# A change to a kernel

A Trainium2 kernel in raw Bass. Each change is traced through the code before it is run; then its result is given, and at the end why.

## The inputs

From the reference program:

~~~python
kernel_name = 'mk_adj_resnorm_d2_adj_r2_73db6b'
~~~

The reference program's inputs, by name, type and shape:

~~~text
x: float32 [8, 1024, 256]
adj: float32 [1024, 1024]
L0_gnn_Wq: float32 [256, 256]
L0_gnn_Wk: float32 [256, 256]
L0_gnn_Wv: float32 [256, 256]
L1_gnn_Wq: float32 [256, 256]
L1_gnn_bq: float32 [256]
L1_gnn_Wk: float32 [256, 256]
L1_gnn_bk: float32 [256]
L1_gnn_Wv: float32 [256, 256]
L1_gnn_bv: float32 [256]
L1_gnn_Wo: float32 [256, 256]
L1_gnn_bo: float32 [256]
~~~

## The kernel

This version passes the check below. Parts that the changes do not touch are left out, as marked.

~~~python
from contextlib import ExitStack
import numpy as np
import concourse.bass as bass
from concourse import mybir
ALU = mybir.AluOpType
ACT = mybir.ActivationFunctionType
F32 = mybir.dt.float32
F32R = mybir.dt.float32r
B, N, D, H = 8, 1024, 256, 8
HD = D // H
P = 128
C = D // P
T = N // P
HALF = 512
TH = HALF // P
HPG = P // HD
HG = H // HPG
GQ = 256
QT = GQ // P
UPG = QT * HPG
GROUPS = HG * (N // GQ)
UNITS = GROUPS * UPG
MASK = 1.0e9
EPS = 1e-5
QSCALE = -1.0 / float(np.sqrt(np.float32(HD)))
RING = 6
SUMS, COLS = 6, 7
WO_BANK = (COLS, COLS, 1, SUMS)
TURN_AT = 6
NRING = 3
ADJ = 4
def job_list():
    jobs = [(("xT", c, q), "dve") for q in range(2) for c in range(C)]
    jobs += [(("G", 0, m), "dve") for m in range(C)]
    jobs += [(("v0", p), "dve") for p in range(T // 2)]
    jobs += [(("rel", 0, m), "dve") for m in range(T)]
    jobs += [(("G", 1, m), "dve") for m in range(C)]
    jobs += [(("out", 0, t), "dve") for t in range(TH)]
    jobs += [(("rel", 1, m), "dve") for m in range(TURN_AT)]
    jobs += [(("x1T", 0, c), "dve") for c in range(C)]
    jobs += [(("rel", 1, m), "dve") for m in range(TURN_AT, T)]
    jobs += [(("qk", 0, w), "act") for w in range(2)]
    jobs += [(("out", 1, t), "dve") for t in range(TH)]
    jobs += [(("qk", 0, 2), "act"), (("v1", 0, 0), "dve")]
    jobs += [(("x1T", 1, c), "dve") for c in range(C)]
    jobs += [(("v1", 0, 1), "dve")]
    jobs += [(("qk", 1, w), "act") for w in range(2)]
    jobs += [(("v1", 1, p), "dve") for p in range(TH // 2)]
    jobs += [(("qk", h, w), "act") for h, w in ((1, 2), (0, 3), (1, 3))]
    return jobs
JOBS = job_list()
CUT = [name for name, _ in JOBS if name[0] in ("xT", "G", "v0", "rel", "x1T")]
QK_ORDER = [name[1:] for name, _ in JOBS if name[0] == "qk"]
INDEX = {name: i for i, (name, _) in enumerate(JOBS)}
DRAINS = {e: sum(1 for _, x in JOBS if x == e) for e in ("act", "dve")}
FIRST_BANK = (4 - (len(JOBS) - 2)) % RING
def bank(name):
    return (INDEX[name] + FIRST_BANK) % RING
def filled(name):
    return INDEX[name] + 1
def drained(name):
    i = INDEX[name]
    e = JOBS[i][1]
    return e, sum(1 for _, x in JOBS[:i + 1] if x == e)
def cut_high(name):
    return CUT.index(name) + 1
def act_copies_second(u):
    g, r = divmod(u, UPG)
    return r == 3 or (g >= 6 and r == 2)
def out_bank(g):
    return SUMS if g < GROUPS - 1 else 0
def unit(u):
    g, r = divmod(u, UPG)
    hg, qp = divmod(g, N // GQ)
    qi, j = divmod(r, HPG)
    return g, hg, qp * GQ, qi, j
def build(nc, x, adj, wq0, wk0, wv0, wq1, bq1, wk1, bk1, wv1, bv1, wo1, bo1, out):
    with ExitStack() as ctx:
        def sb(name, shape, dt=F32):
            return ctx.enter_context(nc.sbuf_tensor(name, shape, dt))
        def sem(name):
            return ctx.enter_context(nc.semaphore(name))
        PS = ctx.enter_context(nc.psum_tensor("PS", [P, 8, HALF], F32))
        def overlay(size, *sets):
            found = []
            for one in sets:
                with ExitStack() as place:
                    for name, shape, dt in one:
                        found.append(place.enter_context(nc.sbuf_tensor(name, shape, dt)))
            sb(sets[0][0][0] + "_place", [P, size])
            return found
# ... lines 92 to 100 left out
        ident = sb("ident", [P, P])
        ones = sb("ones", [P, HD])
        pick = sb("pick", [P, 1])
        mhalf = sb("mhalf", [P, T])
# ... lines 105 to 107 left out
        x1 = sb("x1", [P, T, D])
        qhi = QO = sb("QO", [P, HG, N])
        qlo = sb("qlo", [P, HG, N])
        k0 = sb("k0", [P, 2, N])
        QS = sb("QS", [P, 2, HPG, GQ])
        KS0 = sb("KS0", [P, HPG, N])
        vs, v0h = overlay(T * D, [("vs", [P, T, D], F32)], [("v0h", [P, T, D], F32R)])
        KS1, adjr, sq, rf = overlay(
            HPG * N,
            [("KS1", [P, HPG, N], F32)],
            [("adjr", [P, ADJ, HALF], F32),
             ("sq", [P, 2, HALF], F32),
             ("rf", [P, 2, HALF], F32)])
        pt, nr, rel, xT, v0l, k1, G, x1Ta, _, x1Tb = overlay(
            2 * HPG * T * GQ + NRING * N,
            [("pt", [P, 2, HPG, T, GQ], F32), ("nr", [P, NRING, N], F32)],
            [("rel", [P, 2, T, HALF], F32R),
             ("xT", [P, 2, C, N], F32R),
# ... lines 126 to 129 left out
            [("before_x1Tb", [P, 2 * T * HALF], F32), ("x1Tb", [P, 2, C, HALF], F32R)])
        stats = sb("stats", [P, T, 6])
        nsq = sb("nsq", [P, T])
        rnorm = sb("rnorm", [P, T])
        mv = sb("mv", [P, T, 2])
        rstd = sb("rstd", [P, T])
        shift = sb("shift", [P, T])
        least = sb("least", [P, UNITS])
        rowsum = sb("rowsum", [P, UNITS])
        rrow = sb("rrow", [P, UPG])
        v0 = (v0h, v0l)
        x1T = ((x1Ta[:], x1Tal[:]), (x1Tb[:, 0], x1Tb[:, 1]))
        sums = QO[:, HG - 1, HALF:N]
        rexp = k0[:, 0, 0:QT * P].rearrange("p (q j d) -> p q j d", q=QT, j=HPG)
        rT = k0[:, 1, 0:GQ]
        w0, w1in = [pt[:, 0, k, 0:6].rearrange("p (w c) d -> p w c d", c=C) for k in range(2)]
        passed = sem("passed")
        w0_in = sem("w0_in")
        w1_in = sem("w1_in")
        wo_in = sem("wo_in")
        mask_in = [sem(f"mask_in{k}") for k in range(2)]
        consts = sem("consts")
        setup_pe = sem("setup_pe")
        setup_high = sem("setup_high")
        setup_dve = sem("setup_dve")
        w1_high = sem("w1_high")
        w1_low = sem("w1_low")
        bias_ready = sem("bias_ready")
        mask_ready = sem("mask_ready")
        x_in = sem("x_in")
        adj_in = [sem(f"adj_in{k}") for k in range(ADJ)]
        bank_filled = sem("bank_filled")
        high = sem("high")
        act_drained = sem("act_drained")
        dve_drained = sem("dve_drained")
        rel_cut = sem("rel_cut")
# ... lines 166 to 170 left out
        rnorm_ready = sem("rnorm_ready")
        stat_step = sem("stat_step")
        var_ready = sem("var_ready")
        pool_step = sem("pool_step")
        rstd_ready = sem("rstd_ready")
        x1_ready = sem("x1_ready")
        x1b_ready = sem("x1b_ready")
        hi_ready = sem("hi_ready")
        lo_ready = sem("lo_ready")
        ks_in = [[sem(f"ks_in{g}{j}") for j in range(HPG)] for g in range(HG)]
        qs_in = [[sem(f"qs_in{g}{j}") for j in range(HPG)] for g in range(2)]
        scores = sem("scores")
        masked = sem("masked")
# ... lines 184 to 190 left out
        rT_filled = sem("rT_filled")
        rT_ready = sem("rT_ready")
        pv_done = sem("pv_done")
        o_ready = sem("o_ready")
        wo_filled = sem("wo_filled")
        wo_drained = sem("wo_drained")
        y_ready = sem("y_ready")
        out_done = sem("out_done")
        block = ctx.enter_context(nc.Block())
        xv = x.rearrange("b (t p) d -> b p t d", p=P)
        ov = out.rearrange("b (t p) d -> b p t d", p=P)
        adjv = adj.rearrange("(t p) n -> p t n", p=P)
        wview = lambda w: w.rearrange("(c p) e -> p c e", p=P)
        row = lambda v: v.rearrange("(a n) -> a n", a=1)
        K_LOADS = 16 * 2 * 4
        def alone(eng, signal, value):
            eng.wait_ge(signal, value)
            eng.sem_inc(passed, 1)
        def load_x(sp, b):
            sp.dma_start(xs[:], xv[bass.ds(b, 1)].rearrange("o p t d -> p (o t) d")).then_inc(x_in, 16)
        def load_adj(sp, i):
            h, m = divmod(i, T)
            sp.dma_start(adjr[:, i % ADJ], adjv[:, m, h * HALF:(h + 1) * HALF]).then_inc(adj_in[i % ADJ], 16)
        def load_k(sp, hg, cols, inc):
            for j in range(HPG):
                for r in range(4):
                    sp.dma_start((KS1 if hg else KS0)[r * HD:(r + 1) * HD, j, cols],
                                 (k1 if hg else k0)[j * HD:(j + 1) * HD, r % 2, cols]).then_inc(ks_in[hg][j], inc)
        def load_q(sp, g):
            _, hg, q0, _, _ = unit(g * UPG)
            for j in range(HPG):
                for r, src in enumerate((qhi, qhi, qlo, qlo)):
                    sp.dma_start(QS[r * HD:(r + 1) * HD, g % 2, j, :],
                                 src[j * HD:(j + 1) * HD, hg, q0:q0 + GQ]).then_inc(qs_in[g % 2][j], 16)
        def load_first_q(sp):
            for j in range(HPG):
                for r, src in enumerate((qhi, qhi, qlo, qlo)):
                    sp.dma_start(QS[r * HD:(r + 1) * HD, :, j, :],
                                 src[j * HD:(j + 1) * HD, 0, 0:2 * GQ].rearrange("p (g q) -> p g q", g=2)) \
                      .then_inc(qs_in[0][j], 16)
        @block.sync
        def _(sp):
            for w, src in enumerate((wq0, wk0, wv0)):
                sp.dma_start(w0[:, w], wview(src)).then_inc(w0_in, 16)
            for w, src in enumerate((wq1, wk1, wv1)):
                sp.dma_start(w1in[:, w], wview(src)).then_inc(w1_in, 16)
            for dst, src in ((bqc, bq1), (bkc, bk1)):
                for c in range(C):
                    sp.dma_start(dst[:, c:c + 1], src[c * P:(c + 1) * P].rearrange("(p a) -> p a", a=1)) \
                      .then_inc(w1_in, 16)
            load_x(sp, 0)
            for k in range(2):
                tiles = slice(k * TH, (k + 1) * TH)
                sp.dma_start(negmask[:, tiles], adjv[:, tiles]).then_inc(mask_in[k], 16)
            sp.dma_start(wo[:], wview(wo1)).then_inc(wo_in, 16)
            for dst, src in ((bvb, bv1), (bob, bo1)):
                sp.dma_start(dst[:], row(src).to_broadcast([P, D])).then_inc(wo_in, 16)
            for i in range(ADJ):
                load_adj(sp, i)
            with sp.Fori(0, B) as b:
                for i in range(ADJ, 2 * T):
                    h0, m0 = divmod(i - ADJ, T)
                    sp.wait_ge(dve_drained, 1 + b * DRAINS["dve"] + drained(("rel", h0, m0))[1])
                    load_adj(sp, i)
                first, second = slice(0, HALF), slice(HALF, N)
                sp.wait_ge(lo_ready, b * 4 * HG + 1)
                load_k(sp, 0, first, 16)
                sp.wait_ge(lo_ready, b * 4 * HG + 2)
                load_first_q(sp)
                sp.wait_ge(lo_ready, b * 4 * HG + QK_ORDER.index((1, 0)) + 1)
                load_k(sp, 0, second, 16)
                sp.wait_ge(lo_ready, (b + 1) * 4 * HG)
                load_k(sp, 1, slice(0, N), 32)
                sp.wait_ge(x1_ready, 1 + (b + 1) * T)
                load_x(sp, (b + 1) % B)
                for g in range(2, GROUPS):
                    sp.wait_ge(scores, 1 + b * UNITS + (g - 1) * UPG)
                    load_q(sp, g)
                sp.wait_ge(scores, 1 + (b + 1) * UNITS)
                for i in range(ADJ):
                    load_adj(sp, i)
                sp.wait_ge(y_ready, (b + 1) * T)
                sp.dma_start(ov[bass.ds(b, 1)].rearrange("o p t d -> p (o t) d"), x1[:]).then_inc(out_done, 16)
            sp.wait_ge(x_in, (B + 1) * 16)
            for k in range(ADJ):
                sp.wait_ge(adj_in[k], (B * (2 * T // ADJ) + 1) * 16)
            sp.wait_ge(out_done, 16 + B * 16)
        def inverse_deviation(pool, b, k, tiles, steps):
            pool.wait_ge(var_ready, b * 3 + k + 1)
            pool.tensor_tensor(rstd[:, tiles], mv[:, tiles, 1], eps[:, tiles], ALU.add).then_inc(pool_step, 1)
            pool.wait_ge(pool_step, steps + 1)
            return pool.tensor_tensor(rstd[:, tiles], rstd[:, tiles], mhalf[:, tiles], ALU.pow)
        @block.gpsimd
        def _(pool):
            pool.memset(ident[:], 0.0).then_inc(pool_step, 1)
            pool.memset(pick[:], 0.0).then_inc(pool_step, 1)
            for dst, value in ((ones, 1.0), (mhalf, -0.5), (eps, EPS), (minus, -1.0)):
                pool.memset(dst[:], value).then_inc(consts, 1)
            pool.wait_ge(pool_step, 2)
            pool.affine_select(out=ident[:], in_=ident[:], compare_op=ALU.not_equal, fill=1.0, base=0,
                               pattern=[[-1, P]], channel_multiplier=1).then_inc(consts, 1)
            for g in range(HPG):
                pool.affine_select(out=pick[:], in_=pick[:], compare_op=ALU.not_equal, fill=1.0,
                                   base=-g * HD, pattern=[[0, 1]], channel_multiplier=1).then_inc(pool_step, 1)
                pool.wait_ge(pool_step, 3 + g)
            pool.memset(rnorm[:], 0.0).then_inc(consts, 1)
            first = 2 + HPG
            per = 6
            with pool.Fori(0, B) as b:
                for h in range(2):
                    tiles = slice(h * TH, (h + 1) * TH)
                    pool.wait_ge(nsq_ready, b * 2 + h + 1)
                    pool.tensor_tensor(rnorm[:, tiles], nsq[:, tiles], mhalf[:, tiles], ALU.pow) \
                        .then_inc(rnorm_ready, 1)
                    inverse_deviation(pool, b, h, tiles, first + b * per + h).then_inc(rstd_ready, 1)
                    if h == 0:
                        alone(pool, rstd_ready, b * 2 + 1)
                        for t in range(2):
                            pool.tensor_scalar(x1[:, t], x1[:, t], mv[:, t, 0:1], rstd[:, t:t + 1],
                                               ALU.subtract, ALU.mult).then_inc(x1_ready, 1)
                pool.wait_ge(wo_in, 16 * 3)
                for h in range(2):
                    for t in range(h * TH, (h + 1) * TH):
                        if t == h * TH:
                            pool.wait_ge(bank_filled, b * len(JOBS) + filled(("x1T", h, C - 1)))
                        pool.tensor_tensor(x1[:, t], x1[:, t], bob[:], ALU.add).then_inc(x1b_ready, 1)
                for g in range(GROUPS):
                    pool.wait_ge(probs, b * UNITS + (g + 1) * UPG)
                    pool.tensor_tensor(rrow[:], rowsum[:, g * UPG:(g + 1) * UPG], minus[:], ALU.pow) \
                        .then_inc(rrow_ready, 1)
                    alone(pool, rT_filled, 1 + b * GROUPS + g)
                    alone(pool, rrow_ready, b * GROUPS + g + 1)
                    pool.tensor_copy(rexp, rrow[:].rearrange("p (q j a) -> p q j a", q=QT, a=1)
                                     .to_broadcast([P, QT, HPG, HD])).then_inc(rexp_ready, 1)
                steps = first + b * per + 2
                inverse_deviation(pool, b, 2, slice(0, T), steps).then_inc(pool_step, 1)
                pool.wait_ge(pool_step, steps + 2)
                pool.tensor_tensor(shift[:], mv[:, :, 0], rstd[:], ALU.mult).then_inc(pool_step, 1)
                pool.wait_ge(pool_step, steps + 3)
                pool.tensor_tensor(shift[:], shift[:], minus[:], ALU.mult).then_inc(pool_step, 1)
                alone(pool, pool_step, steps + 4)
                for t in range(T):
                    pool.tensor_scalar(x1[:, t], x1[:, t], rstd[:, t:t + 1], shift[:, t:t + 1],
                                       ALU.mult, ALU.add).then_inc(y_ready, 1)
        @block.tensor
        def _(pe):
            mm = nc.tensor.matmul
            for s in (pv_done, scores, rT_filled):
                pe.sem_inc(s, 1)
            def wait_drained(b, name):
                e, n = drained(name)
                pe.wait_ge(act_drained if e == "act" else dve_drained, 1 + b * DRAINS[e] + n)
            def start_job(b, name):
                i = INDEX[name]
                if i >= RING:
                    wait_drained(b, JOBS[i - RING][0])
                return PS[:, bank(name)]
            def three_passes(to, stationary, moving, first, final):
                for n, (r, k) in enumerate(((0, 0), (0, 1), (1, 0))):
                    last = mm(to, stationary(r), moving(k), start=first and n == 0, stop=final and n == 2)
                return last
            pe.wait_ge(consts, 6)
# ... lines 353 to 360 left out
            with pe.Fori(0, B) as b:
# ... lines 362 to 369 left out
                def project_g(h):
                    cols = slice(h * HALF, (h + 1) * HALF)
                    to = [start_job(b, ("G", h, m)) for m in range(C)]
                    for k in range(2):
                        if h == 0 and k == 1:
                            wait_drained(b, ("xT", C - 1, 0))
                        for m in range(C):
                            for c in range(C):
                                for r in range(2 - k):
                                    last = mm(to[m], A0[:, r, c, m * P:(m + 1) * P], xT[:, k, c, cols],
                                              start=(k == c == r == 0), stop=(k == 1 and c == C - 1))
                            if k == 1:
                                last.then_inc(bank_filled, 1)
# ... lines 383 to 395 left out
                def add_squares(h, m):
                    pe.wait_ge(squared, b * 2 * T + h * T + m + 1)
                    g = m % 4
                    mm(PS[g * HD:(g + 1) * HD, SUMS], ones[:], sq[:, m % 2],
                       start=(m < 4), stop=(m >= 4)).then_inc(sums_added, 1)
                def rel_tiles(h, tiles):
                    if tiles[0] == 0:
                        wait_drained(b, ("G", h, C - 1))
                    for m in tiles:
                        to = start_job(b, ("rel", h, m))
                        for c in range(C):
                            last = three_passes(to, lambda r: xT[:, r, c, m * P:(m + 1) * P],
                                                lambda k: G[:, k, c, :], c == 0, c == C - 1)
                        last.then_inc(bank_filled, 1)
                        if m >= 2:
                            add_squares(h, m - 2)
                def norm_columns(h):
                    pe.wait_ge(sums_out, b * 2 + h + 1)
                    for t in range(TH):
                        last = mm(PS[:, COLS, t:t + 1], sums[:, t * P:(t + 1) * P], pick[:],
                                  start=True, stop=True)
                    last.then_inc(cols_ready, 1)
                def out_tiles(h):
                    pe.wait_ge(rel_cut, b * 2 * T + (h + 1) * T)
                    for t in range(TH):
                        to = start_job(b, ("out", h, t))
                        for m in range(T):
                            last = three_passes(to[:, 0:D], lambda r: rel[:, r, m, t * P:(t + 1) * P],
                                                lambda k: v0[k][:, m, :], m == 0, m == T - 1)
                        last.then_inc(bank_filled, 1)
                        if t == 0:
                            norm_columns(h)
                def turn_x1(h):
                    pe.wait_ge(x1_ready, 1 + b * T + (h + 1) * TH)
                    for c in range(C):
                        to = start_job(b, ("x1T", h, c))
                        for i in range(TH):
                            last = nc.tensor.transpose(to[:, i * P:(i + 1) * P],
                                                       x1[:, h * TH + i, c * P:(c + 1) * P], ident[:])
                        last.then_inc(bank_filled, 1)
                def project_qk(h, parts):
                    for w in parts:
                        hg, q = divmod(w, 2)
                        to = start_job(b, ("qk", h, w))
                        for k in range(2):
                            if w == 0:
                                if k:
                                    wait_drained(b, ("x1T", h, C - 1))
                                else:
                                    pe.wait_ge(high, b * len(CUT) + cut_high(("x1T", h, C - 1)))
                            for c in range(C):
                                for r in range(2 - k):
                                    last = mm(to, w1[:, 0 if q else 1, r, c, hg * P:(hg + 1) * P],
                                              x1T[h][k][:, c, :], start=(k == c == r == 0),
                                              stop=(k == 1 and c == C - 1))
                        last.then_inc(bank_filled, 1)
                def values(h, pairs):
                    for p in pairs:
                        to = start_job(b, ("v1", h, p))
                        for i in range(2):
                            t = 2 * p + i
                            for c in range(C):
                                last = three_passes(to[:, i * D:(i + 1) * D],
                                                    lambda r: x1T[h][r][:, c, t * P:(t + 1) * P],
                                                    lambda k: w1[:, 2, k, c, :], c == 0, c == C - 1)
                        last.then_inc(bank_filled, 1)
# ... lines 462 to 475 left out
                out_tiles(1)
                project_qk(0, (2,))
                values(0, (0,))
                turn_x1(1)
                values(0, (1,))
                project_qk(1, (0, 1))
                values(1, (0, 1))
                project_qk(1, (2,))
                project_qk(0, (3,))
                def score(u):
                    g, hg, q0, qi, j = unit(u)
                    if u >= 2:
                        pe.wait_ge(masked, b * UNITS + u - 1)
                    if qi == 0 and g % 2 == 0:
                        pe.wait_ge(qs_in[0][j], (b * (GROUPS // 2) + g // 2 + 1) * 16 * 4)
                    if qi == 0 and g % 2 == 1 and g > 1:
                        pe.wait_ge(qs_in[1][j], (b * (GROUPS // 2 - 1) + g // 2) * 16 * 4)
                    if qi == 0 and q0 == 0:
                        pe.wait_ge(ks_in[hg][j], (b + 1) * K_LOADS)
                    for h in range(2):
                        last = mm(PS[:, 2 * (u % 2) + h], QS[:, g % 2, j, qi * P:(qi + 1) * P].bitcast(F32R),
                                  (KS1 if hg else KS0)[:, j, h * HALF:(h + 1) * HALF].bitcast(F32R),
                                  start=True, stop=True)
                    last.then_inc(scores, 1)
                def turn(u):
                    pe.wait_ge(probs, b * UNITS + u + 1)
                    for k, (free, done) in enumerate(((pt_a, turned_a), (pt_b, turned_b))):
                        pe.wait_ge(free, 1 + b * UNITS + u)
                        for i in range(TH):
                            t = k * TH + i
                            last = nc.tensor.transpose(PS[:, 4 + k, i * P:(i + 1) * P],
                                                       nr[:, u % NRING, t * P:(t + 1) * P], ident[:])
                        last.then_inc(done, 1)
                def outputs(g, t):
                    hg = unit(g * UPG)[1]
                    if t == 0:
                        pe.wait_ge(pt_a, 1 + b * UNITS + (g + 1) * UPG)
                        pe.wait_ge(pt_b, 1 + b * UNITS + (g + 1) * UPG)
                        if g < GROUPS - 1:
                            pe.wait_ge(o_ready, 1 + b * GROUPS + g)
                    for j in range(HPG):
                        h = hg * HPG + j
                        last = mm(PS[j * HD:(j + 1) * HD, out_bank(g), 0:GQ], vs[:, t, h * HD:(h + 1) * HD],
                                  pt[:, g % 2, j, t, :], start=(t == 0), stop=(t == T - 1))
                    if t == T - 1:
                        last.then_inc(pv_done, 1)
                def turn_rowsums(g):
                    pe.wait_ge(rexp_ready, b * GROUPS + g + 1)
                    pe.wait_ge(rT_ready, 1 + b * GROUPS + g)
                    for qi in range(QT):
                        last = nc.tensor.transpose(PS[:, COLS, qi * P:(qi + 1) * P],
                                                   rexp[:, qi].rearrange("p j d -> p (j d)"), ident[:])
                    last.then_inc(rT_filled, 1)
                def project_out(p):
                    if p == 0:
                        pe.wait_ge(wo_in, 16 * 3)
                    pe.wait_ge(o_ready, 1 + b * GROUPS + GROUPS // 2 + p + 1)
                    for i in range(2):
                        t = 2 * p + i
                        for c in range(C):
                            last = mm(PS[:, WO_BANK[p], i * D:(i + 1) * D], QO[:, c, t * P:(t + 1) * P],
                                      wo[:, c, :], start=(c == 0), stop=(c == C - 1))
                    last.then_inc(wo_filled, 1)
                wait_drained(b, ("qk", 1, 1))
                wait_drained(b, ("v1", 1, 0))
                score(0)
                wait_drained(b, ("v1", 1, 1))
                wait_drained(b, ("qk", 1, 2))
                score(1)
                project_qk(1, (3,))
                wait_drained(b, ("qk", 1, 3))
                for u in range(UNITS):
                    g, r = divmod(u, UPG)
                    if u + 2 < UNITS:
                        score(u + 2)
                    if g >= 6 and r == 1:
                        project_out(g - 6)
                    turn(u)
# ... lines 554 to 559 left out
                for t in range(T):
                    if t == TH:
                        pe.wait_ge(wo_drained, 1 + b * (T // 2) + 2)
                        turn_rowsums(GROUPS - 1)
                    outputs(GROUPS - 1, t)
                project_out(2)
                project_out(3)
        @block.scalar
        def _(act):
# ... lines 569 to 577 left out
            with act.Fori(0, B) as b:
                def fill_wait(name):
                    act.wait_ge(bank_filled, b * len(JOBS) + filled(name))
                    return PS[:, bank(name)]
                def high_half(dst, name):
                    act.activation(dst, fill_wait(name), ACT.Copy).then_inc(high, 1)
# ... lines 584 to 588 left out
                for p in range(T // 2):
                    high_half(v0h[:, 2 * p:2 * p + 2, :].rearrange("p t d -> p (t d)"), ("v0", p))
                def rel_high(h, tiles):
                    for m in tiles:
                        i = h * T + m
                        act.wait_ge(dve_drained, 1 + b * DRAINS["dve"] + drained(("rel", h, m))[1])
                        act.activation(rel[:, 0, m, :], rf[:, i % 2], ACT.Copy).then_inc(high, 1)
                        if i >= 2:
                            act.wait_ge(sums_added, b * 2 * T + i - 1)
                        act.activation(sq[:, i % 2], rf[:, i % 2], ACT.Square).then_inc(squared, 1)
                def move_sums(h):
                    act.wait_ge(sums_added, b * 2 * T + (h + 1) * T)
                    if h:
                        act.wait_ge(cols_ready, b * 2 + h)
                    act.activation(sums, PS[:, SUMS], ACT.Copy).then_inc(sums_out, 1)
                def high_x1T(h):
                    for c in range(C):
                        high_half(x1T[h][0][:, c, :], ("x1T", h, c))
                def drain_qk(h, parts):
                    for w in parts:
                        hg, q = divmod(w, 2)
                        n = QK_ORDER.index((h, w))
                        if n == 0:
# ... lines 612 to 614 left out
                        act.activation(rf[:, n % 2], fill_wait(("qk", h, w)), ACT.Identity,
                                       bias=(bqc if q else bkc)[:, hg:hg + 1],
                                       scale=QSCALE if q else 1.0).then_inc(act_drained, 1)
                        act.wait_ge(act_drained, 1 + b * DRAINS["act"] + drained(("qk", h, w))[1])
                        dst = qhi[:, hg] if q else (k1 if hg else k0)[:, 0]
                        act.activation(dst[:, h * HALF:(h + 1) * HALF].bitcast(F32R), rf[:, n % 2],
                                       ACT.Copy).then_inc(hi_ready, 1)
# ... lines 622 to 635 left out
                def exps(u):
                    act.wait_ge(masked, b * UNITS + u + 1)
                    act.activation(nr[:, u % NRING], nr[:, u % NRING], ACT.Exp, bias=least[:, u:u + 1],
                                   scale=-1.0, accum_out=rowsum[:, u:u + 1]).then_inc(probs, 1)
                def rowsums_out(g):
                    act.wait_ge(rT_filled, 1 + b * GROUPS + g + 1)
                    act.wait_ge(o_ready, 1 + b * GROUPS + g)
                    act.activation(rT, PS[:, COLS, 0:GQ], ACT.Copy).then_inc(rT_ready, 1)
                exps(0)
                drain_qk(1, (3,))
                exps(1)
                for u in range(UNITS):
                    g, r = divmod(u, UPG)
                    _, _, _, qi, j = unit(u)
                    if u == UPG + HPG - 1:
                        for head in range(HPG):
                            act.wait_ge(ks_in[1][head], (b + 1) * K_LOADS)
                    if r == 0 and g >= 2:
                        act.wait_ge(pv_done, 1 + b * GROUPS + g - 1)
                    act.wait_ge(turned_a, b * UNITS + u + 1)
                    act.activation(pt[:, g % 2, j, 0:TH, qi * P:(qi + 1) * P],
                                   PS[:, 4].rearrange("p (t q) -> p t q", q=P), ACT.Copy).then_inc(pt_a, 1)
                    if act_copies_second(u):
                        act.wait_ge(turned_b, b * UNITS + u + 1)
                        act.activation(pt[:, g % 2, j, TH:T, qi * P:(qi + 1) * P],
                                       PS[:, 5].rearrange("p (t q) -> p t q", q=P), ACT.Copy).then_inc(pt_b, 1)
                    if u + 2 < UNITS:
                        exps(u + 2)
                    if g >= 1 and r == 6:
                        rowsums_out(g - 1)
                rowsums_out(GROUPS - 1)
        @block.vector
        def _(dve):
            v = nc.vector
            for s in (dve_drained, pt_b, o_ready, x1_ready, wo_drained):
                dve.sem_inc(s, 1)
            dve.sem_inc(out_done, 16)
            dve.wait_ge(setup_high, 2 * C)
            for m in range(C):
                v.tensor_tensor(A0[:, 1, m, :], PS[:, m, 0:D], A0[:, 0, m, :].bitcast(F32),
                                ALU.subtract).then_inc(setup_dve, 1)
                v.tensor_tensor(wv0T[:, 1, m, :], PS[:, 2 + m, 0:D], wv0T[:, 0, m, :].bitcast(F32),
                                ALU.subtract).then_inc(setup_dve, 1)
            dve.wait_ge(w1_high, 3)
            for w in range(3):
                v.tensor_tensor(w1[:, w, 1], w1in[:, w], w1[:, w, 0].bitcast(F32), ALU.subtract) \
                    .then_inc(w1_low, 1)
            v.tensor_scalar(bqc[:], bqc[:], QSCALE, None, ALU.mult).then_inc(bias_ready, 1)
            for k in range(2):
                dve.wait_ge(mask_in[k], 16)
                tiles = slice(k * TH, (k + 1) * TH)
                v.tensor_scalar(negmask[:, tiles], negmask[:, tiles], 1.0, -MASK, ALU.subtract, ALU.mult) \
                    .then_inc(mask_ready, 1)
            dve.wait_ge(mask_ready, 2)
            with dve.Fori(0, B) as b:
                def fill_wait(name):
                    dve.wait_ge(bank_filled, b * len(JOBS) + filled(name))
                    return PS[:, bank(name)]
                def low_half(dst, hi, name):
                    dve.wait_ge(high, b * len(CUT) + cut_high(name))
                    v.tensor_tensor(dst, PS[:, bank(name)], hi.bitcast(F32), ALU.subtract) \
                        .then_inc(dve_drained, 1)
                for q in range(2):
                    for c in range(C):
                        cols = slice(q * HALF, (q + 1) * HALF)
                        low_half(xT[:, 1, c, cols], xT[:, 0, c, cols], ("xT", c, q))
                for m in range(C):
# ... lines 703 to 706 left out
                def low_x1T(h):
                    for c in range(C):
                        low_half(x1T[h][1][:, c, :], x1T[h][0][:, c, :], ("x1T", h, c))
                def mask_rel(h):
                    def cut_rel(m):
                        i = h * T + m
                        dve.wait_ge(high, b * len(CUT) + cut_high(("rel", h, m)))
                        v.tensor_tensor(rel[:, 1, m, :], rf[:, i % 2], rel[:, 0, m, :].bitcast(F32),
                                        ALU.subtract).then_inc(rel_cut, 1)
                    for m in range(T):
# ... lines 717 to 721 left out
                        v.tensor_tensor(rf[:, i % 2], fill_wait(("rel", h, m)), adjr[:, i % ADJ], ALU.mult) \
                            .then_inc(dve_drained, 1)
                        if m >= 1 and not (h == 1 and m == TURN_AT):
                            cut_rel(m - 1)
                        if h == 1 and m in (2, 3):
                            normalise([m])
                        if h == 1 and m == TURN_AT - 1:
                            cut_rel(m)
                            low_x1T(0)
                    cut_rel(T - 1)
                def norm_out(h):
                    dve.wait_ge(cols_ready, b * 2 + h + 1)
                    v.tensor_copy(nsq[:, h * TH:(h + 1) * TH], PS[:, COLS, 0:TH]).then_inc(nsq_ready, 1)
                def residual(h):
                    dve.wait_ge(rnorm_ready, b * 2 + h + 1)
                    if h == 0:
                        dve.wait_ge(out_done, 16 + b * 16)
                    for i in range(TH):
                        t = h * TH + i
                        v.scalar_tensor_tensor(out=x1[:, t], in0=fill_wait(("out", h, i))[:, 0:D],
                                               scalar=rnorm[:, t:t + 1], in1=xs[:, t], op0=ALU.mult,
                                               op1=ALU.add).then_inc(dve_drained, 1)
                        dve.wait_ge(dve_drained, 1 + b * DRAINS["dve"] + drained(("out", h, i))[1])
                        v.bn_stats(stats[:, t], x1[:, t]).then_inc(stat_step, 1)
                    alone(dve, stat_step, b * 2 * T + (h + 1) * TH)
                    for i in range(TH):
                        t = h * TH + i
                        last = v.bn_aggr(mv[:, t], stats[:, t])
                    last.then_inc(var_ready, 1)
                def normalise(tiles):
                    dve.wait_ge(rstd_ready, b * 2 + tiles[0] // TH + 1)
                    for t in tiles:
                        v.tensor_scalar(x1[:, t], x1[:, t], mv[:, t, 0:1], rstd[:, t:t + 1],
                                        ALU.subtract, ALU.mult).then_inc(x1_ready, 1)
                def cut(h, parts):
                    for w in parts:
                        hg, q = divmod(w, 2)
                        n = QK_ORDER.index((h, w))
                        cols = slice(h * HALF, (h + 1) * HALF)
                        kh = (k1 if hg else k0)
                        hi, lo = (qhi[:, hg], qlo[:, hg]) if q else (kh[:, 0], kh[:, 1])
                        dve.wait_ge(hi_ready, b * 4 * HG + n + 1)
                        v.tensor_tensor(lo[:, cols].bitcast(F32R), rf[:, n % 2], hi[:, cols], ALU.subtract) \
                            .then_inc(lo_ready, 1)
                def add_bv(h, pairs):
                    if h == 0 and pairs[0] == 0:
                        dve.wait_ge(wo_in, 16 * 3)
                    for p in pairs:
                        t = h * TH + 2 * p
                        src = fill_wait(("v1", h, p)).rearrange("p (t d) -> p t d", d=D)
                        v.tensor_tensor(vs[:, t:t + 2, :], src, bvb[:].rearrange("p (a d) -> p a d", a=1)
                                        .to_broadcast([P, 2, D]), ALU.add).then_inc(dve_drained, 1)
                mask_rel(0)
                for m in range(C):
                    low_half(G[:, 1, m, :], G[:, 0, m, :], ("G", 1, m))
                norm_out(0)
                residual(0)
                mask_rel(1)
                cut(0, (0, 1))
                norm_out(1)
                residual(1)
                normalise(range(TH, T))
                cut(0, (2,))
                add_bv(0, (0,))
                low_x1T(1)
                add_bv(0, (1,))
                cut(1, (0, 1))
                add_bv(1, (0, 1))
                def mask_scores(u):
                    _, _, q0, qi, _ = unit(u)
                    if u >= NRING:
                        dve.wait_ge(turned_b, b * UNITS + u - NRING + 1)
                    alone(dve, scores, 1 + b * UNITS + u + 1)
                    k = 2 * (u % 2)
                    v.tensor_tensor_reduce(out=nr[:, u % NRING], in0=PS[:, k:k + 2].rearrange("p k n -> p (k n)"),
                                           in1=negmask[:, q0 // P + qi], scale=1.0, scalar=3.0e38,
                                           op0=ALU.add, op1=ALU.min,
                                           accum_out=least[:, u:u + 1]).then_inc(masked, 1)
                def group_out(g):
                    _, hg, q0, _, _ = unit(g * UPG)
                    dve.wait_ge(pv_done, 1 + b * GROUPS + g + 1)
                    dve.wait_ge(rT_ready, 1 + b * GROUPS + g + 1)
                    v.tensor_tensor(QO[:, hg, q0:q0 + GQ], PS[:, out_bank(g), 0:GQ], rT, ALU.mult) \
                        .then_inc(o_ready, 1)
                def residual_out(p):
                    if p == 0:
                        dve.wait_ge(x1b_ready, (b + 1) * T)
                    dve.wait_ge(wo_filled, b * (T // 2) + p + 1)
                    dst = x1[:, 2 * p:2 * p + 2, :].rearrange("p t d -> p (t d)")
                    v.tensor_tensor(dst, PS[:, WO_BANK[p]], dst, ALU.add).then_inc(wo_drained, 1)
                def residual_stats(p, i):
                    dve.wait_ge(wo_drained, 1 + b * (T // 2) + p + 1)
                    v.bn_stats(stats[:, 2 * p + i], x1[:, 2 * p + i]).then_inc(stat_step, 1)
                mask_scores(0)
                cut(1, (2,))
                cut(0, (3,))
                mask_scores(1)
                cut(1, (3,))
                for u in range(UNITS):
                    g, r = divmod(u, UPG)
                    _, _, _, qi, j = unit(u)
                    if r == 0 and g >= 2:
                        group_out(g - 2)
                    if u + 2 < UNITS:
                        mask_scores(u + 2)
                    if u == 2 * UPG - 1:
                        for head in range(HPG):
                            dve.wait_ge(ks_in[1][head], (b + 1) * K_LOADS)
                    if not act_copies_second(u):
                        dve.wait_ge(turned_b, b * UNITS + u + 1)
                        v.tensor_copy(pt[:, g % 2, j, TH:T, qi * P:(qi + 1) * P],
                                      PS[:, 5].rearrange("p (t q) -> p t q", q=P)).then_inc(pt_b, 1)
                    if g >= 6 and r == 2:
                        residual_out(g - 6)
                    if g >= 6 and r in (4, 5):
                        residual_stats(g - 6, r - 4)
                group_out(GROUPS - 2)
                group_out(GROUPS - 1)
                for p in (2, 3):
                    residual_out(p)
                    for i in range(2):
                        residual_stats(p, i)
                    alone(dve, stat_step, b * 2 * T + T + 2 * p + 2)
                    for t in range(T - 2) if p == 2 else (T - 2, T - 1):
                        last = v.bn_aggr(mv[:, t], stats[:, t])
                last.then_inc(var_ready, 1)
_INS = ["x", "adj", "L0_gnn_Wq", "L0_gnn_Wk", "L0_gnn_Wv", "L1_gnn_Wq", "L1_gnn_bq", "L1_gnn_Wk", "L1_gnn_bk",
        "L1_gnn_Wv", "L1_gnn_bv", "L1_gnn_Wo", "L1_gnn_bo"]
def kernel(**inputs):
# ... lines 851 to 854 left out
    for name in _INS:
        a = np.ascontiguousarray(inputs[name])
        arrays[f"in_{name}"] = a
        args.append(nc.dram_tensor(f"in_{name}", a.shape, mybir.dt.from_np(a.dtype), kind="ExternalInput").ap())
    out = nc.dram_tensor("out_0", (B, N, D), F32, kind="ExternalOutput").ap()
# ... lines 860 to 863 left out
~~~

## The check

Each version is built for the chip and then run in the instruction-level simulator with its race detector on. The run must end, and the outputs must be finite and agree with the reference within bounds. A version can fail by a data race, a semaphore race, a deadlock, NaN or inf, wrong values, a read of memory that it has not written, or a refusal by the build. The simulator fills memory that was never written with NaN and refuses most reads of bytes that still belong to an earlier tile.

## Change 1, to the kernel above

~~~diff
--- before.py
+++ after.py
@@ -27,6 +27,7 @@
 SUMS, COLS = 6, 7
 WO_BANK = (COLS, COLS, 1, SUMS)
 TURN_AT = 6
+PARTS = 3
 NRING = 3
 ADJ = 4
 def job_list():
@@ -148,6 +149,7 @@
         w1_in = sem("w1_in")
         wo_in = sem("wo_in")
         mask_in = [sem(f"mask_in{k}") for k in range(2)]
+        stacks_ready = sem("stacks_ready")
         consts = sem("consts")
         setup_pe = sem("setup_pe")
         setup_high = sem("setup_high")
@@ -202,7 +204,8 @@
         adjv = adj.rearrange("(t p) n -> p t n", p=P)
         wview = lambda w: w.rearrange("(c p) e -> p c e", p=P)
         row = lambda v: v.rearrange("(a n) -> a n", a=1)
-        K_LOADS = 16 * 2 * 4
+        K_LOADS = 16 * 2 * PARTS
+        Q_LOADS = 16 * PARTS
         def alone(eng, signal, value):
             eng.wait_ge(signal, value)
             eng.sem_inc(passed, 1)
@@ -213,18 +216,18 @@
             sp.dma_start(adjr[:, i % ADJ], adjv[:, m, h * HALF:(h + 1) * HALF]).then_inc(adj_in[i % ADJ], 16)
         def load_k(sp, hg, cols, inc):
             for j in range(HPG):
-                for r in range(4):
+                for r in range(PARTS):
                     sp.dma_start((KS1 if hg else KS0)[r * HD:(r + 1) * HD, j, cols],
                                  (k1 if hg else k0)[j * HD:(j + 1) * HD, r % 2, cols]).then_inc(ks_in[hg][j], inc)
         def load_q(sp, g):
             _, hg, q0, _, _ = unit(g * UPG)
             for j in range(HPG):
-                for r, src in enumerate((qhi, qhi, qlo, qlo)):
+                for r, src in enumerate((qhi, qhi, qlo)):
                     sp.dma_start(QS[r * HD:(r + 1) * HD, g % 2, j, :],
                                  src[j * HD:(j + 1) * HD, hg, q0:q0 + GQ]).then_inc(qs_in[g % 2][j], 16)
         def load_first_q(sp):
             for j in range(HPG):
-                for r, src in enumerate((qhi, qhi, qlo, qlo)):
+                for r, src in enumerate((qhi, qhi, qlo)):
                     sp.dma_start(QS[r * HD:(r + 1) * HD, :, j, :],
                                  src[j * HD:(j + 1) * HD, 0, 0:2 * GQ].rearrange("p (g q) -> p g q", g=2)) \
                       .then_inc(qs_in[0][j], 16)
@@ -276,7 +279,7 @@
                 sp.wait_ge(adj_in[k], (B * (2 * T // ADJ) + 1) * 16)
             sp.wait_ge(out_done, 16 + B * 16)
         def inverse_deviation(pool, b, k, tiles, steps):
-            pool.wait_ge(var_ready, b * 3 + k + 1)
+            pool.wait_ge(var_ready, b * 4 + k + 1)
             pool.tensor_tensor(rstd[:, tiles], mv[:, tiles, 1], eps[:, tiles], ALU.add).then_inc(pool_step, 1)
             pool.wait_ge(pool_step, steps + 1)
             return pool.tensor_tensor(rstd[:, tiles], rstd[:, tiles], mhalf[:, tiles], ALU.pow)
@@ -295,16 +298,17 @@
                 pool.wait_ge(pool_step, 3 + g)
             pool.memset(rnorm[:], 0.0).then_inc(consts, 1)
             first = 2 + HPG
-            per = 6
+            per = 7
             with pool.Fori(0, B) as b:
                 for h in range(2):
                     tiles = slice(h * TH, (h + 1) * TH)
                     pool.wait_ge(nsq_ready, b * 2 + h + 1)
                     pool.tensor_tensor(rnorm[:, tiles], nsq[:, tiles], mhalf[:, tiles], ALU.pow) \
                         .then_inc(rnorm_ready, 1)
-                    inverse_deviation(pool, b, h, tiles, first + b * per + h).then_inc(rstd_ready, 1)
+                    for k, part in enumerate((tiles,) if h == 0 else (slice(TH, T - 1), slice(T - 1, T))):
+                        inverse_deviation(pool, b, h + k, part, first + b * per + h + k).then_inc(rstd_ready, 1)
                     if h == 0:
-                        alone(pool, rstd_ready, b * 2 + 1)
+                        alone(pool, rstd_ready, b * 3 + 1)
                         for t in range(2):
                             pool.tensor_scalar(x1[:, t], x1[:, t], mv[:, t, 0:1], rstd[:, t:t + 1],
                                                ALU.subtract, ALU.mult).then_inc(x1_ready, 1)
@@ -322,8 +326,8 @@
                     alone(pool, rrow_ready, b * GROUPS + g + 1)
                     pool.tensor_copy(rexp, rrow[:].rearrange("p (q j a) -> p q j a", q=QT, a=1)
                                      .to_broadcast([P, QT, HPG, HD])).then_inc(rexp_ready, 1)
-                steps = first + b * per + 2
-                inverse_deviation(pool, b, 2, slice(0, T), steps).then_inc(pool_step, 1)
+                steps = first + b * per + 3
+                inverse_deviation(pool, b, 3, slice(0, T), steps).then_inc(pool_step, 1)
                 pool.wait_ge(pool_step, steps + 2)
                 pool.tensor_tensor(shift[:], mv[:, :, 0], rstd[:], ALU.mult).then_inc(pool_step, 1)
                 pool.wait_ge(pool_step, steps + 3)
@@ -487,9 +491,9 @@
                     if u >= 2:
                         pe.wait_ge(masked, b * UNITS + u - 1)
                     if qi == 0 and g % 2 == 0:
-                        pe.wait_ge(qs_in[0][j], (b * (GROUPS // 2) + g // 2 + 1) * 16 * 4)
+                        pe.wait_ge(qs_in[0][j], (b * (GROUPS // 2) + g // 2 + 1) * Q_LOADS)
                     if qi == 0 and g % 2 == 1 and g > 1:
-                        pe.wait_ge(qs_in[1][j], (b * (GROUPS // 2 - 1) + g // 2) * 16 * 4)
+                        pe.wait_ge(qs_in[1][j], (b * (GROUPS // 2 - 1) + g // 2) * Q_LOADS)
                     if qi == 0 and q0 == 0:
                         pe.wait_ge(ks_in[hg][j], (b + 1) * K_LOADS)
                     for h in range(2):
@@ -536,6 +540,7 @@
                             last = mm(PS[:, WO_BANK[p], i * D:(i + 1) * D], QO[:, c, t * P:(t + 1) * P],
                                       wo[:, c, :], start=(c == 0), stop=(c == C - 1))
                     last.then_inc(wo_filled, 1)
+                pe.wait_ge(stacks_ready, 2)
                 wait_drained(b, ("qk", 1, 1))
                 wait_drained(b, ("v1", 1, 0))
                 score(0)
@@ -670,6 +675,8 @@
             for s in (dve_drained, pt_b, o_ready, x1_ready, wo_drained):
                 dve.sem_inc(s, 1)
             dve.sem_inc(out_done, 16)
+            v.memset(QS[PARTS * HD:P], 0.0).then_inc(stacks_ready, 1)
+            v.memset(KS0[PARTS * HD:P], 0.0).then_inc(stacks_ready, 1)
             dve.wait_ge(setup_high, 2 * C)
             for m in range(C):
                 v.tensor_tensor(A0[:, 1, m, :], PS[:, m, 0:D], A0[:, 0, m, :].bitcast(F32),
@@ -743,13 +750,15 @@
                                                op1=ALU.add).then_inc(dve_drained, 1)
                         dve.wait_ge(dve_drained, 1 + b * DRAINS["dve"] + drained(("out", h, i))[1])
                         v.bn_stats(stats[:, t], x1[:, t]).then_inc(stat_step, 1)
-                    alone(dve, stat_step, b * 2 * T + (h + 1) * TH)
-                    for i in range(TH):
-                        t = h * TH + i
-                        last = v.bn_aggr(mv[:, t], stats[:, t])
-                    last.then_inc(var_ready, 1)
+                        if i == TH - 1 or (h == 1 and i == TH - 2):
+                            alone(dve, stat_step, b * 2 * T + t + 1)
+                            for n in range(h * TH, t + 1) if h == 0 or i < TH - 1 else (t,):
+                                last = v.bn_aggr(mv[:, n], stats[:, n])
+                            last.then_inc(var_ready, 1)
+                        if h == 1 and i == TH - 2:
+                            normalise(range(TH, T - 1))
                 def normalise(tiles):
-                    dve.wait_ge(rstd_ready, b * 2 + tiles[0] // TH + 1)
+                    dve.wait_ge(rstd_ready, b * 3 + (0, 1, 2)[(tiles[0] >= TH) + (tiles[0] == T - 1)] + 1)
                     for t in tiles:
                         v.tensor_scalar(x1[:, t], x1[:, t], mv[:, t, 0:1], rstd[:, t:t + 1],
                                         ALU.subtract, ALU.mult).then_inc(x1_ready, 1)
@@ -780,7 +789,7 @@
                 cut(0, (0, 1))
                 norm_out(1)
                 residual(1)
-                normalise(range(TH, T))
+                normalise([T - 1])
                 cut(0, (2,))
                 add_bv(0, (0,))
                 low_x1T(1)
~~~

### Trace

1. The hunks, in order.
 - Constant `PARTS = 3`, and a new semaphore `stacks_ready`.
 - `K_LOADS` becomes 16\*2\*3 = 96 and `Q_LOADS` = 48 is new.
 - `load_k`, `load_q` and `load_first_q` issue three row blocks instead of four (KS0, KS1, QS; `ks_in`, `qs_in`).
 - `inverse_deviation` waits on `var_ready` with 4 per batch. Pool has `per = 7`, the second half is split into tiles 4..6 and 7, `rstd_ready` counts 3 per batch, and the final `steps` and index change.
 - `score` uses `Q_LOADS`. PE waits for `stacks_ready` 2 before `score(0)`.
 - DVE memsets QS[96:128] and KS0[96:128].
 - `residual` aggregates tiles 4..6 early and normalises them. `normalise` has a new count, and the later call becomes `normalise([T - 1])`.

2. Product terms. HD = 256/8 = 32. The Q rows are hi, hi, lo. The K rows `r % 2` are hi, lo, hi. The contraction gives QhKh + QhKl + QlKh. Only QlKl is dropped. `three_passes` drops the same low-by-low term elsewhere in the kernel. With lo being the rounding residue, the lost term is second order, so values stay close to the reference.

3. K counts. For hg 0, `load_k(sp, 0, first, 16)` and `load_k(sp, 0, second, 16)` give each `ks_in[0][j]` 3\*16 + 3\*16 = 96. For hg 1, a single call with inc 32 gives 3\*32 = 96. The waits `(b + 1) * K_LOADS` in PE, ACT and DVE ask for 96, 192, and so on. All match, and only full totals are waited for.

4. Q counts. `load_first_q` adds 48 to `qs_in[0][j]` and fills both slots. Groups 2, 4 and 6 add 48 each, so a batch adds 192. The wait `(b*4 + g//2 + 1) * 48` asks for 48, 96, 144, 192. Groups 3, 5 and 7 add 144 to `qs_in[1][j]`, against `(b*3 + g//2)*48` = 48, 96, 144. Batch 7, group 7 asks for (21+3)\*48 = 1152, and 8\*144 = 1152. No surplus and no shortage.

5. What do the matmul operands hold in partitions 96..127? `score` still reads `QS[:, ...]` and KS over all 128 partitions. QS[96:128] is memset before the loop and no later DMA reaches it, since `(r + 1) * HD` ends at 96. The same holds for KS0. Both have their own `sb` allocation or printed place. PE waits `pe.wait_ge(stacks_ready, 2)` before `score(0)`, and both increments come from DVE, in order. `score(1)` and later scores follow on PE.

6. KS1 gets no memset. Is its block 96..127 unwritten, or NaN? KS1 shares its place with adjr (4\*512 = 2048 words), sq (1024) and rf (1024), and 2048 + 1024 + 1024 = 4096 = HPG\*N. The three sets cover the whole row on all partitions. adjr slots 0..3 are all loaded, sq slots 0 and 1 are written by Square, and rf slots 0 and 1 by the rel multiply and the qk drain. So every byte was written before the first hg 1 score. The contents are adjacency values, squares and projections, all finite. The matching QS rows are zero, so the extra products are 0. With infinities absent, no NaN arises.

7. Is that leftover data ordered against the PE read? The last rf write is the drain of (1,3) on ACT. Its chain is `hi_ready`, DVE `cut(1, (3,))`, `lo_ready`, then sp `wait_ge(lo_ready, (b + 1) * 4 * HG)`, the K loads, `ks_in[1][j]`, and PE at g = 4 (q0 == 0, qi == 0). The sq writes precede that on ACT. The adjr loads were waited for by the DVE multiply: the wait itself is in a partly left out part of `mask_rel`, and DVE's reads need it. DVE's later `lo_ready` carries it on.

8. The reverse direction. Next-batch adjr loads follow `sp.wait_ge(scores, 1 + (b + 1) * UNITS)`. DVE's rf writes follow `alone(dve, scores, ...)` of unit 63. ACT's sq writes follow `masked` of unit 63 through `exps(63)`. All come after the last KS1 read.

9. Legality of the memsets. The start partition is 96 with 32 partitions, fp32, 2048 and 4096 words per partition, inside the tensors. Scores read them as `.bitcast(F32R)`, and zero needs no rounding. Might the builder object to an F32-written operand read as F32R? QS and KS are already F32 tensors filled by F32 DMAs, but a memset is a new kind of producer. The Trainium skill does not say; nothing printed shows a refusal. Left-out setup lines could only matter if they used QS or KS0 as scratch, and none is shown doing so.

10. DVE aggregation. With h = 0 it fires at i = 3: `stat_step` b\*16+4, aggregate 0..3, `var_ready` 4b+1. With h = 1, i = 2: t = 6, wait b\*16+7, `range(4, 7)`, `var_ready` 4b+2, then `normalise(range(4, 7))`. With i = 3: wait b\*16+8, tile 7 alone, 4b+3. The end of the batch adds 4b+4. `stat_step` still gains 16 per batch, so the final waits b\*16+14 and +16 hold. Each aggregate has a semaphore wait on its stats, which the Trainium skill's VectorE page names as one of the things that make a same-engine read after write safe.

11. Pool counts. The setup leaves `pool_step` at 2 + 4 = 6 = `first`. Calls at offsets 0, 1 and 2 wait for +1, +2 and +3. The final part starts at +3 and adds four, giving 7 = `per`. For b = 1 the first call waits 6+7+1 = 14, and 13 increments precede its own. `var_ready` indices 0, 1, 2, 3 ask for 4b+1..4b+4, in the DVE order of step 10.

12. `rstd_ready` counts 3 per batch. `normalise([2])` and `([3])` use index 0 and ask 3b+1. `range(4, 7)` uses index 1 and asks 3b+2. `[7]` uses 1+1 = 2 and asks 3b+3. `alone(pool, rstd_ready, b * 3 + 1)` fits. `normalise` is defined after `residual` in text but before `residual(0)` is called, so the closure resolves.

13. Could the mid-residual wait hang? DVE at i = 2 waits for Pool, which needs `nsq_ready` 2b+2 from `norm_out(1)`, already issued, and `var_ready` 4b+2, already incremented. Pool then waits for 4b+3, which DVE gives after ("out",1,3). PE's `start_job` for that job needs the job six earlier, ("rel",1,7), drained in `mask_rel(1)`. No cycle. `x1_ready` still gains 4 in the second half (3 + 1), so `turn_x1(1)` gets 1+8b+8.

14. Overlaps. Pool reads mv[:, 4:7, 1] and DVE writes mv[:, 7]: elements 9, 11, 13 against 14, 15. Pool writes rstd 7 only after DVE has finished reading 4..6 or at least other columns. DVE's rewrites of x1[4..6] touch other tiles than the residual of tile 7. The final Pool pow over all of rstd follows `var_ready` 4b+4, after every DVE read. Disjoint or ordered.

15. Weighing. No count disagrees, no wait loses its source, and no added access is unordered. The riskiest new access is the hg 1 score reading KS1[96:128], never filled under that name. It closes with the full cover by adjr, sq and rf and the zeros from `v.memset(QS[PARTS * HD:P], 0.0)`. The residual doubt is the builder's view of the memset feeding an F32R operand. The forecast is a pass.

Verdict before the run: it passes the check (chance of passing: 82 in 100).

### Result

The version read memory that it had not written, or went out of bounds.

~~~text
RuntimeError: Attempt to read data for sbuf tensor KS1 (id: 33) accessed memory that's potentially conflicting with
  - adjr (line 90, 
~~~

## Trying a fix

The message refuses a read through `KS1`, id 33, of bytes held by `adjr`. Line 90, given for `adjr`, is by count the `found.append(...)` line of `overlay`; the rest is cut. `load_k` now stops at row 3*32 = 96, but `score` still reads `KS1[:, j, ...]` on 128 partitions from group 4. Rows 96..127 were last written as `adjr`, `sq` and `rf`; finite leftovers and zero `QS` rows do not make them `KS1` data. The line `for r in range(PARTS)` in `load_k` set this off. A repair must write those rows as `KS1` in every batch or stop reading them. A memset would have to follow every scratch use in each batch, so contracting over rows 0..95 is simpler. `QS` and `KS0` are read in the same matmul and take the same bound.

~~~diff
--- before.py
+++ after.py
@@ -498,6 +498,7 @@
                         pe.wait_ge(ks_in[hg][j], (b + 1) * K_LOADS)
                     for h in range(2):
-                        last = mm(PS[:, 2 * (u % 2) + h], QS[:, g % 2, j, qi * P:(qi + 1) * P].bitcast(F32R),
-                                  (KS1 if hg else KS0)[:, j, h * HALF:(h + 1) * HALF].bitcast(F32R),
+                        last = mm(PS[:, 2 * (u % 2) + h],
+                                  QS[0:PARTS * HD, g % 2, j, qi * P:(qi + 1) * P].bitcast(F32R),
+                                  (KS1 if hg else KS0)[0:PARTS * HD, j, h * HALF:(h + 1) * HALF].bitcast(F32R),
                                   start=True, stop=True)
                     last.then_inc(scores, 1)
~~~

Both operands start at partition 0 and have 96 rows, all filled by the three DMA blocks whose full counts PE awaits. The output still has 128 partitions, and the omitted rows contributed only zeros. No semaphore count or space total moves; the two memsets stay, ordered and harmless. The risks are a refusal of a 96-row F32R contraction and a fault in the split normalisation that appears only later. Both look small, so a pass is expected. Chance of passing: 88 in 100.

The patched version passed the check.

The run confirms that reading rows 0 to 95 removes the refused read, and that three products keep the values within bounds; the patched version was not run on a chip. The patch cures the fault and keeps all of the change. It leaves idle code: nothing reads the memset rows of `QS` and `KS0` any more, so both memsets, `stacks_ready` and PE's wait on it could go, which no run tested.

## Why change 1 failed

The check "refuses most reads of bytes that still belong to an earlier tile": ownership of the bytes decides here, not their value. Before the change the four blocks of `load_k` wrote every row of KS1 under its own name in each batch, after the scratch uses and before the first hg 1 score.

On a chip, step 6's argument holds by the code: those rows meet the zeros of QS, and finite leftovers times zero add nothing. The harm is thus only the checker's objection, provided adjacency, squares and projections stay finite (not run).

The trace in hindsight. Step 6 found the exact place: "KS1 gets no memset". It then closed on the values being finite and multiplied by zero, and so took bytes written under another name as written. The check as stated, the `overlay` call, the three-block `load_k` and the full-partition read in `score` were all printed and showed the refusal before the run. Step 15 repeated the error: it named KS1[96:128] "never filled under that name" as the riskiest access and still closed it with the QS memset.

Step 3's 96 is right and stays in the patched version. Step 7's remark that the sq writes precede the last rf write on ACT is sound. The patched version keeps the new variance and normalise counts of steps 10 to 13 unchanged, and passed with them.

To carry over. When a change narrows the writes to a tensor that shares its place with others while a reader keeps its full extent, check that every byte read was written under that tensor's own name after the others last wrote it; finite leftovers times zero do not satisfy this checker.
